# A change to a kernel

A Trainium2 kernel in raw Bass. Each change is traced through the code before it is run; then its result is given, and at the end why.

## The inputs

The reference program's inputs, by name, type and shape:

~~~text
r_dense_x: float32 [2048, 128]
ids: int32 [2048, 26]
tbl_0: float32 [12500, 128]
tbl_1: float32 [1250, 128]
tbl_2: float32 [12500, 128]
tbl_3: float32 [125000, 128]
tbl_4: float32 [12500, 128]
tbl_5: float32 [12500, 128]
tbl_6: float32 [1000, 128]
tbl_7: float32 [12500, 128]
tbl_8: float32 [1000, 128]
tbl_9: float32 [1250, 128]
tbl_10: float32 [12500, 128]
tbl_11: float32 [1000, 128]
tbl_12: float32 [1000, 128]
tbl_13: float32 [1000, 128]
tbl_14: float32 [1000, 128]
tbl_15: float32 [1250, 128]
tbl_16: float32 [1250, 128]
tbl_17: float32 [1250, 128]
tbl_18: float32 [1250, 128]
tbl_19: float32 [1250, 128]
tbl_20: float32 [1250, 128]
tbl_21: float32 [1000, 128]
tbl_22: float32 [1000, 128]
tbl_23: float32 [1250, 128]
tbl_24: float32 [1000, 128]
tbl_25: float32 [1000, 128]
W_top1: float32 [479, 512]
b_top1: float32 [512]
W_top2: float32 [512, 256]
b_top2: float32 [256]
W_top3: float32 [256, 1]
~~~

## The kernel

This version passes the check below.

~~~python
from contextlib import ExitStack
import numpy as np
import concourse.bass as bass
from concourse import mybir
from concourse.alu_op_type import AluOpType as ALU
ACT = mybir.ActivationFunctionType
F32 = mybir.dt.float32
F32R = mybir.dt.float32r
I32 = mybir.dt.int32
P = 128
B = 2048
D = 128
F = 26
TILES = B // P
CT = 2
CHUNKS = TILES // CT
CS = CT * P
Q = 32
QUADS = P // Q
ONE_HOT = [6, 8, 11, 12, 13, 14, 21, 22, 24, 25]
GATHERED = [f for f in range(F) if f not in ONE_HOT]
NO, NG = len(ONE_HOT), len(GATHERED)
ROWS = 1000
KT = 8
assert ROWS <= KT * P
DENSE = 26
ORDER = GATHERED + [DENSE] + ONE_HOT
NF = F + 1
GROUP = 4
GROUPS = [list(range(g, min(g + GROUP, NG))) for g in range(0, NG, GROUP)]
NGR = len(GROUPS)
GS = NF - 1
ROW_BUFS = 3
PK = (NF - 1) // 2
PAIRS = PK * NF
ZT = [(s, min(P, PAIRS - s)) for s in range(0, PAIRS, P)]
NZ = len(ZT)
FULL = sum(n == P for _, n in ZT)
H1, H2 = 512, 256
T1, T2 = H1 // P, H2 // P
MLP_USES = T1 + T2 + 1
RING = 16
UNITS = NO * KT
HALF = NO // 2
AHEAD = RING // KT
assert UNITS % RING == 0 and PAIRS == NF * (NF - 1) // 2 and AHEAD == 2 and KT % 2 == 0
TURNS = [("T", t, g) for t in range(CT) for g in range(NGR)]
FIRST = [("L", 0), TURNS[0], ("L", 1), TURNS[1], ("L", 2), ("L", 3), TURNS[2], ("L", 4), ("L", 5), TURNS[3],
         ("L", 6), ("L", 7), TURNS[4], ("L", 8), TURNS[5], ("L", 9), TURNS[6], TURNS[7]]
STEADY = [("L", 0), ("L", 1), ("L", 2), ("L", 3), TURNS[0], ("L", 4), TURNS[1], ("L", 5), TURNS[2], ("L", 6), TURNS[3],
          ("L", 7), TURNS[4], ("L", 8), TURNS[5], ("L", 9), TURNS[6], TURNS[7]]
FINAL = [("L", 0), ("L", 1), ("L", 2), ("L", 3), TURNS[0], ("L", 4), TURNS[1], ("L", 5), TURNS[2], ("L", 6), TURNS[3],
         ("L", 7), ("L", 8), ("L", 9), TURNS[4], TURNS[5], TURNS[6], TURNS[7]]
BANKS = 4
NU = len(STEADY)
assert NU == len(FIRST) == len(FINAL) == NO + CT * NGR
def use(c, what):
    order = FIRST if c == 0 else FINAL if c == CHUNKS - 1 else STEADY
    return c * NU + order.index(what)
def build(nc, t_, out):
    ctx = ExitStack()
    with ctx:
        def sb(name, shape, dt=F32):
            return ctx.enter_context(nc.sbuf_tensor(name, shape, dt))
        def pb(name, shape):
            return ctx.enter_context(nc.psum_tensor(name, shape, F32))
        def sem(name):
            return ctx.enter_context(nc.semaphore(name))
        gather_ids = sb("gather_ids", [P, TILES, NG], I32)
        rows = [sb(f"rows{b}", [P, NG, D]) for b in range(ROW_BUFS)]
        xt = sb("xt", [P, CS, NF])
        dense_x = sb("dense_x", [P, CS])
        ids = [sb(f"ids{h}", [P, HALF, CS], I32) for h in range(2)]
        ids_from = sb("ids_from", [P, NO, CS])
        onehot = sb("onehot", [P, RING, CS], F32R)
        table = sb("table", [P, NO, 2, KT, D], F32R)
        first_i = sb("first_i", [P, 1], I32)
        first = sb("first", [P, 1])
        ident = sb("ident", [P, P])
        lower = sb("lower", [P, PK, PK])
        zs = sb("zs", [P, GS, Q])
        packed = [sb(f"packed{t}", [P, PK, NF]) for t in range(CT)]
        zt = sb("zt", [P, NZ + 1, CS])
        h1 = sb("h1", [P, T1, CS])
        h2 = sb("h2", [P, T2, CS])
        w1 = sb("w1", [P, NZ + 1, H1])
        w2 = sb("w2", [P, T1, H2])
        cols = sb("cols", [P, T1 + T2 + T2])
        y = sb("y", [P, TILES])
        raw = [b[:, a:a + n, :].rearrange("p a s -> p (a s)").rearrange("p (k d) -> p k d", k=KT)
               for b, a, n in ((h1, 0, T1), (zt, 0, NZ + 1), (w1, 0, 2), (w1, 2, 2), (w2, 0, T1))]
        RAWS = len(raw)
        ps_tr = [pb(f"ps_tr{i}", [P, 512]) for i in range(BANKS)]
        ps_gram = pb("ps_gram", [P, Q, Q])
        ps_mlp = pb("ps_mlp", [P, 512])
        ps_zt = pb("ps_zt", [P, 512])
        s_gids = sem("s_gids")
        s_ids = [sem(f"s_ids{h}") for h in range(2)]
        s_from = sem("s_from")
        s_densex = sem("s_densex")
        s_densez = sem("s_densez")
        s_rows = [[sem(f"s_rows{b}_{g}") for g in range(NGR)] for b in range(ROW_BUFS)]
        s_raw = [sem(f"s_raw{j}") for j in range(NO)]
        s_w = sem("s_w")
        s_cols = sem("s_cols")
        s_out = sem("s_out")
        s_ident = sem("s_ident")
        s_const = sem("s_const")
        s_first = sem("s_first")
        s_high = sem("s_high")
        s_low = sem("s_low")
        s_unit = sem("s_unit")
        s_unit_used = sem("s_unit_used")
        s_tr = sem("s_tr")
        s_evac = sem("s_evac")
        s_xdense = sem("s_xdense")
        s_gram = sem("s_gram")
        s_zero = sem("s_zero")
        s_zs = sem("s_zs")
        s_pack1 = sem("s_pack1")
        s_packed = sem("s_packed")
        s_ztps = sem("s_ztps")
        s_zt = sem("s_zt")
        s_mlp = sem("s_mlp")
        s_act = sem("s_act")
        s_carrier = {e: sem(f"s_carrier_{e}") for e in ("dve", "pool", "sp")}
        def bank(c, what):
            return ps_tr[use(c, what) % BANKS]
        def mlp_bank(n):
            return (ps_mlp, ps_zt)[n % 2]
        block = ctx.enter_context(nc.Block())
        @block.sync
        def _(sp):
            def load_ids(c, h):
                if c > 0:
                    sp.wait_ge(s_from, (c - 1) * 2 + h + 1)
                    sp.sem_inc(s_carrier["sp"], 1)
                sp.dma_start(ids[h][:, :, :].rearrange("p a s -> p (a s)"),
                             t_["ids_onehot"][c * 2 + h:c * 2 + h + 1, :].to_broadcast([P, HALF * CS])
                             ).then_inc(s_ids[h], 16)
            def load_dense_x(c):
                if c > 0:
                    sp.wait_ge(s_xdense, c)
                    sp.sem_inc(s_carrier["sp"], 1)
                sp.dma_start(dense_x[:, :], t_["dense"][:, c * CS:(c + 1) * CS]).then_inc(s_densex, 16)
            def load_dense_z(c):
                if c > 0:
                    sp.wait_ge(s_mlp, (c - 1) * MLP_USES + T1)
                    sp.sem_inc(s_carrier["sp"], 1)
                sp.dma_start(zt[:, NZ, :], t_["dense"][:, c * CS:(c + 1) * CS]).then_inc(s_densez, 16)
            def load_raw(j):
                if j >= RAWS:
                    sp.wait_ge(s_low, j - RAWS + 1)
                sp.dma_start(raw[j % RAWS][:, :, :], t_[f"tbl_{ONE_HOT[j]}"].rearrange("(p k) d -> p k d", k=KT)
                             ).then_inc(s_raw[j], 16)
            sp.dma_start(gather_ids[:, :, :], t_["ids_gather"].rearrange("p (t f) -> p t f", t=TILES)).then_inc(s_gids, 16)
            load_ids(0, 0)
            for j in range(3):
                load_raw(j)
            load_ids(0, 1)
            for j in range(3, NO):
                load_raw(j)
            load_dense_x(0)
            for h in range(2):
                load_ids(1, h)
            sp.dma_start(cols[:, :], t_["cols"]).then_inc(s_cols, 16)
            sp.wait_ge(s_low, NO)
            load_dense_z(0)
            sp.dma_start(w1[:, 0:FULL, :], t_["w1"][0:FULL * P, :].rearrange("(k p) n -> p k n", p=P)).then_inc(s_w, 16)
            sp.dma_start(w1[0:ZT[-1][1], FULL, :], t_["w1"][FULL * P:PAIRS, :]).then_inc(s_w, 16)
            sp.dma_start(w1[:, NZ, :], t_["w1"][PAIRS:PAIRS + D, :]).then_inc(s_w, 16)
            sp.dma_start(w2[:, :, :], t_["W_top2"].rearrange("(k p) n -> p k n", p=P)).then_inc(s_w, 16)
            load_dense_x(1)
            for c in range(1, CHUNKS):
                if c + 1 < CHUNKS:
                    for h in range(2):
                        load_ids(c + 1, h)
                    load_dense_x(c + 1)
                load_dense_z(c)
            sp.wait_ge(s_act, (CHUNKS + 1) * MLP_USES)
            sp.dma_start(out.rearrange("(p t) o -> p (t o)", t=TILES), y[:, :]).then_inc(s_out, 16)
            sp.wait_ge(s_out, 16)
        @block.gpsimd
        def _(pool):
            def gather(n, g):
                if n >= ROW_BUFS:
                    pool.wait_ge(s_tr, (n - ROW_BUFS) * NGR + g + 1)
                    pool.sem_inc(s_carrier["pool"], 1)
                for r in GROUPS[g]:
                    pool.indirect_dma_start(
                        rows[n % ROW_BUFS][:, r, :], None, t_[f"tbl_{GATHERED[r]}"],
                        bass.IndirectOffsetOnAxis(ap=gather_ids[:, n, r:r + 1], axis=0)
                    ).then_inc(s_rows[n % ROW_BUFS][g], 16)
            pool.iota(first_i[:, :], pattern=[[0, 1]], base=0, channel_multiplier=-KT).then_inc(s_const, 1)
            pool.memset(ident[:, :], 0.0).then_inc(s_ident, 1)
            pool.memset(lower[:, :, :], 1.0).then_inc(s_const, 1)
            pool.wait_ge(s_ident, 1)
            pool.affine_select(out=ident[:, :], in_=ident[:, :], compare_op=ALU.not_equal, fill=1.0,
                               base=0, pattern=[[-1, P]], channel_multiplier=1).then_inc(s_ident, 1)
            pool.wait_ge(s_const, 2)
            pool.affine_select(out=lower[:, :, :], in_=lower[:, :, :], compare_op=ALU.is_gt, fill=0.0,
                               base=1, pattern=[[1, PK], [-1, PK]], channel_multiplier=0).then_inc(s_const, 1)
            pool.wait_ge(s_gids, 16)
            for n in range(TILES):
                for g in range(NGR):
                    gather(n, g)
        @block.vector
        def _(dve):
            def make_units(c, lo, hi):
                for u in range(lo, hi):
                    j, k = divmod(u, KT)
                    if u % (HALF * KT) == 0:
                        dve.wait_ge(s_from, c * 2 + (j // HALF + 1))
                    if u % 2 == 0 and c * UNITS + u >= RING:
                        dve.wait_ge(s_unit_used, (c * UNITS + u - RING) // 2 + 1)
                    nc.vector.tensor_scalar(onehot[:, u % RING, :], ids_from[:, j, :],
                                            float(k), None, ALU.is_equal).then_inc(s_unit, 1)
            def pack(c, t):
                dve.wait_ge(s_gram, c * CT + t + 1)
                if c * CT + t > 0:
                    dve.wait_ge(s_packed, c * CT + t)
                    dve.sem_inc(s_carrier["dve"], 1)
                nc.vector.transpose(zs[:, :, :], ps_gram[:, :, 0:GS].rearrange("p s g -> p g s")).then_inc(s_zs, 1)
                dve.wait_ge(s_zs, c * CT + t + 1)
                if c > 0:
                    dve.wait_ge(s_ztps, (c - 1) * CT + t + 1)
                nc.vector.tensor_copy(packed[t][:, :, :], zs[:, GS - 1:GS - 1 - PK:-1, NF - 1::-1][:, :, 0:NF]
                                      ).then_inc(s_pack1, 1)
                dve.wait_ge(s_pack1, c * CT + t + 1)
                dve.sem_inc(s_carrier["dve"], 1)
                nc.vector.copy_predicated(packed[t][:, :, 0:PK], lower[:, :, :].bitcast(I32), zs[:, 0:PK, 0:PK]
                                          ).then_inc(s_packed, 1)
            nc.vector.memset(ps_gram[:, :, :], 0.0).then_inc(s_zero, 1)
            dve.wait_ge(s_const, 1)
            nc.vector.tensor_copy(first[:, :], first_i[:, :]).then_inc(s_first, 1)
            for j in range(NO):
                dve.wait_ge(s_high, j + 1)
                nc.vector.tensor_tensor(table[:, j, 1, :, :], raw[j % RAWS][:, :, :],
                                        table[:, j, 0, :, :].bitcast(F32), ALU.subtract).then_inc(s_low, 1)
                make_units(0, j * KT, (j + 1) * KT)
            dve.wait_ge(s_const, 3)
            make_units(1, 0, RING)
            pack(0, 0)
            make_units(1, RING, 2 * RING)
            pack(0, 1)
            for c in range(1, CHUNKS - 1):
                make_units(c, 2 * RING, UNITS)
                make_units(c + 1, 0, RING)
                pack(c, 0)
                make_units(c + 1, RING, 2 * RING)
                pack(c, 1)
            make_units(CHUNKS - 1, 2 * RING, UNITS)
            for t in range(CT):
                pack(CHUNKS - 1, t)
        @block.scalar
        def _(act):
            def high(j):
                act.wait_ge(s_raw[j], 16)
                nc.scalar.copy(table[:, j, 0, :, :], raw[j % RAWS][:, :, :]).then_inc(s_high, 1)
            def shift_ids(c, h):
                act.wait_ge(s_ids[h], (c + 1) * 16)
                if c > 0:
                    act.wait_ge(s_unit, (c - 1) * UNITS + (h + 1) * (HALF * KT))
                nc.scalar.activation(ids_from[:, h * HALF:(h + 1) * HALF, :], ids[h][:, :, :], ACT.Identity,
                                     bias=first[:, :]).then_inc(s_from, 1)
            def evac_table(c, j):
                act.wait_ge(s_unit_used, (c * UNITS + (j + 1) * KT) // 2)
                nc.scalar.copy(xt[:, :, NG + 1 + j], bank(c, ("L", j))[:, 0:CS]).then_inc(s_evac, 1)
            def evac_dense(c):
                act.wait_ge(s_densex, (c + 1) * 16)
                if c > 0:
                    act.wait_ge(s_gram, c * CT)
                nc.scalar.copy(xt[:, :, NG], dense_x[:, :]).then_inc(s_xdense, 1)
            def evac_group(c, t, g):
                act.wait_ge(s_tr, (c * CT + t) * NGR + g + 1)
                n, a = len(GROUPS[g]), GROUPS[g][0]
                nc.scalar.copy(xt[:, t * P:(t + 1) * P, a:a + n].rearrange("p s f -> p f s"),
                               bank(c, ("T", t, g))[:, 0:n * P].rearrange("p (f s) -> p f s", f=n)).then_inc(s_evac, 1)
            def evac_zt(c, t):
                act.wait_ge(s_ztps, c * CT + t + 1)
                nc.scalar.copy(zt[:, 0:FULL, t * P:(t + 1) * P],
                               ps_zt[:, 0:FULL * P].rearrange("p (k s) -> p k s", k=FULL))
                nc.scalar.copy(zt[0:ZT[-1][1], FULL, t * P:(t + 1) * P],
                               ps_zt[0:ZT[-1][1], FULL * P:(FULL + 1) * P]).then_inc(s_zt, 1)
            def relu1(m, j, lo=0, n=CS):
                act.wait_ge(s_mlp, m * MLP_USES + j + 1)
                nc.scalar.activation(h1[:, j, lo:lo + n], mlp_bank(j)[:, 0:n], ACT.Relu, bias=cols[:, j:j + 1]
                                     ).then_inc(s_act, 1)
            def relu2(m, j, lo=0, n=CS):
                act.wait_ge(s_mlp, m * MLP_USES + T1 + j + 1)
                nc.scalar.activation(h2[:, j, lo:lo + n], mlp_bank(T1 + j)[:, 0:n], ACT.Relu,
                                     bias=cols[:, T1 + j:T1 + j + 1]).then_inc(s_act, 1)
            def keep_y(m, tile, n):
                act.wait_ge(s_mlp, m * MLP_USES + MLP_USES)
                nc.scalar.copy(y[:, tile:tile + n], mlp_bank(T1 + T2)[:, 0:n]).then_inc(s_act, 1)
            act.wait_ge(s_first, 1)
            shift_ids(0, 0)
            for j in range(3):
                high(j)
            shift_ids(0, 1)
            for what in FIRST:
                if what[0] == "L":
                    if what[1] + 3 < NO:
                        high(what[1] + 3)
                    evac_table(0, what[1])
                else:
                    evac_group(0, *what[1:])
                if what == ("L", 6):
                    evac_dense(0)
                    shift_ids(1, 0)
            shift_ids(1, 1)
            act.wait_ge(s_cols, 16)
            for c in range(1, CHUNKS - 1):
                evac_dense(c)
                evac_zt(c - 1, 0)
                evac_table(c, 0)
                evac_table(c, 1)
                evac_table(c, 2)
                evac_zt(c - 1, 1)
                evac_table(c, 3)
                evac_group(c, 0, 0)
                for i in range(T1):
                    relu1(c - 1, i)
                    evac_table(c, 4 + i)
                    evac_group(c, (i + 1) // NGR, (i + 1) % NGR)
                    if i == 1:
                        shift_ids(c + 1, 0)
                evac_table(c, 8)
                evac_group(c, 1, 1)
                evac_table(c, 9)
                relu2(c - 1, 0)
                shift_ids(c + 1, 1)
                evac_group(c, 1, 2)
                relu2(c - 1, 1)
                evac_group(c, 1, 3)
                keep_y(c - 1, (c - 1) * CT, CT)
            c = CHUNKS - 1
            evac_dense(c)
            evac_zt(c - 1, 0)
            evac_table(c, 0)
            evac_table(c, 1)
            evac_table(c, 2)
            evac_zt(c - 1, 1)
            evac_table(c, 3)
            evac_group(c, 0, 0)
            for i in range(T1):
                relu1(c - 1, i)
                evac_table(c, 4 + i)
                if i + 1 < NGR:
                    evac_group(c, 0, i + 1)
            evac_table(c, 8)
            evac_table(c, 9)
            for j in range(T2):
                relu2(c - 1, j)
            evac_group(c, 1, 0)
            keep_y(c - 1, (c - 1) * CT, CT)
            evac_zt(c, 0)
            evac_group(c, 1, 1)
            for j in range(T1):
                relu1(c, j, 0, P)
            evac_group(c, 1, 2)
            for j in range(T2):
                relu2(c, j, 0, P)
            keep_y(c, c * CT, 1)
            evac_group(c, 1, 3)
            evac_zt(c, 1)
            for j in range(T1):
                relu1(c + 1, j, P, P)
            for j in range(T2):
                relu2(c + 1, j, P, P)
            keep_y(c + 1, c * CT + 1, 1)
        @block.tensor
        def _(pe):
            def bank_free(c, what):
                if use(c, what) >= BANKS:
                    pe.wait_ge(s_evac, use(c, what) - BANKS + 1)
            def lookup(c, j):
                bank_free(c, ("L", j))
                if c == 0:
                    pe.wait_ge(s_low, j + 1)
                for k in range(KT):
                    if k % 2 == 0:
                        pe.wait_ge(s_unit, c * UNITS + j * KT + k + 2)
                    for part in range(2):
                        i = nc.tensor.matmul(bank(c, ("L", j))[:, 0:CS], table[:, j, part, k, :],
                                             onehot[:, (j * KT + k) % RING, :],
                                             start=(k == 0 and part == 0), stop=(k == KT - 1 and part == 1))
                    if k % 2 == 1:
                        i.then_inc(s_unit_used, 1)
            def turn(c, t, g):
                n = c * CT + t
                bank_free(c, ("T", t, g))
                pe.wait_ge(s_rows[n % ROW_BUFS][g], (n // ROW_BUFS + 1) * (16 * len(GROUPS[g])))
                for k, r in enumerate(GROUPS[g]):
                    i = nc.tensor.transpose(bank(c, ("T", t, g))[:, k * P:(k + 1) * P], rows[n % ROW_BUFS][:, r, :],
                                            ident[:, :])
                i.then_inc(s_tr, 1)
            def gram(c, t):
                pe.wait_ge(s_evac, max(use(c, ("L", NO - 1)), use(c, ("T", t, NGR - 1))) + 1)
                pe.wait_ge(s_xdense, c + 1)
                if c * CT + t > 0:
                    pe.wait_ge(s_zs, c * CT + t)
                else:
                    pe.wait_ge(s_zero, 1)
                for s in range(Q):
                    for q in range(QUADS):
                        x = t * P + q * Q + s
                        i = nc.tensor.matmul(ps_gram[q * Q:q * Q + GS, s, 0:GS], xt[:, x, 0:GS],
                                             xt[:, x, 1:NF], start=True, stop=True)
                i.then_inc(s_gram, 1)
            def turn_pairs(c, t):
                pe.wait_ge(s_packed, c * CT + t + 1)
                if t > 0:
                    pe.wait_ge(s_zt, c * CT + t)
                flat = packed[t][:, :, :].rearrange("p k i -> p (k i)")
                for k, (a, n) in enumerate(ZT):
                    i = nc.tensor.transpose(ps_zt[0:n, k * P:(k + 1) * P], flat[:, a:a + n], ident[:, :])
                i.then_inc(s_ztps, 1)
            def layer1(m, j, lo=0, n=CS, tiles=None):
                if j == 0:
                    pe.wait_ge(s_zt, m * CT + CT if tiles is None else tiles)
                    pe.wait_ge(s_densez, m * 16 + 16 if tiles is None else CHUNKS * 16)
                if j >= 2:
                    pe.wait_ge(s_act, m * MLP_USES + j - 1)
                for k in range(NZ + 1):
                    r = ZT[k][1] if k < NZ else D
                    i = nc.tensor.matmul(mlp_bank(j)[:, 0:n], w1[0:r, k, j * P:(j + 1) * P], zt[0:r, k, lo:lo + n],
                                         start=(k == 0), stop=(k == NZ))
                i.then_inc(s_mlp, 1)
            def layer2(m, j, lo=0, n=CS):
                pe.wait_ge(s_act, m * MLP_USES + T1)
                for k in range(T1):
                    i = nc.tensor.matmul(mlp_bank(T1 + j)[:, 0:n], w2[:, k, j * P:(j + 1) * P], h1[:, k, lo:lo + n],
                                         start=(k == 0), stop=(k == T1 - 1))
                i.then_inc(s_mlp, 1)
            def layer3(m, lo=0, n=CS):
                pe.wait_ge(s_act, m * MLP_USES + T1 + T2)
                for t in range(n // P):
                    for k in range(T2):
                        i = nc.tensor.matmul(mlp_bank(T1 + T2)[:, t:t + 1], h2[:, k, lo + t * P:lo + (t + 1) * P],
                                             cols[:, T1 + T2 + k:T1 + T2 + k + 1], start=(k == 0), stop=(k == T2 - 1))
                i.then_inc(s_mlp, 1)
            pe.wait_ge(s_ident, 2)
            for what in FIRST[:-2]:
                if what[0] == "L":
                    lookup(0, what[1])
                else:
                    turn(0, *what[1:])
            gram(0, 0)
            turn(0, 1, 2)
            turn(0, 1, 3)
            lookup(1, 0)
            lookup(1, 1)
            gram(0, 1)
            pe.wait_ge(s_cols, 16)
            pe.wait_ge(s_w, 16 * 4)
            for c in range(1, CHUNKS - 1):
                turn_pairs(c - 1, 0)
                lookup(c, 2)
                turn_pairs(c - 1, 1)
                lookup(c, 3)
                turn(c, 0, 0)
                for i in range(T1):
                    layer1(c - 1, i)
                    lookup(c, 4 + i)
                    turn(c, (i + 1) // NGR, (i + 1) % NGR)
                lookup(c, 8)
                turn(c, 1, 1)
                lookup(c, 9)
                layer2(c - 1, 0)
                gram(c, 0)
                turn(c, 1, 2)
                layer2(c - 1, 1)
                turn(c, 1, 3)
                lookup(c + 1, 0)
                layer3(c - 1)
                lookup(c + 1, 1)
                gram(c, 1)
            c = CHUNKS - 1
            turn_pairs(c - 1, 0)
            lookup(c, 2)
            turn_pairs(c - 1, 1)
            lookup(c, 3)
            turn(c, 0, 0)
            for i in range(T1):
                layer1(c - 1, i)
                lookup(c, 4 + i)
                if i + 1 < NGR:
                    turn(c, 0, i + 1)
            lookup(c, 8)
            lookup(c, 9)
            layer2(c - 1, 0)
            gram(c, 0)
            layer2(c - 1, 1)
            turn(c, 1, 0)
            layer3(c - 1)
            turn_pairs(c, 0)
            turn(c, 1, 1)
            for j in range(T1):
                layer1(c, j, 0, P, c * CT + 1)
            turn(c, 1, 2)
            for j in range(T2):
                layer2(c, j, 0, P)
            layer3(c, 0, P)
            turn(c, 1, 3)
            gram(c, 1)
            turn_pairs(c, 1)
            for j in range(T1):
                layer1(c + 1, j, P, P, c * CT + 2)
            for j in range(T2):
                layer2(c + 1, j, P, P)
            layer3(c + 1, P, P)
def pair_row(a, b):
    f, g = min(a, b), max(a, b)
    return f * NF - f * (f + 1) // 2 + (g - f - 1)
def kernel(**inputs):
    import concourse.bacc as bacc
    from concourse.bass_utils import run_bass_kernel_spmd
    nc = bacc.Bacc("TRN2", target_bir_lowering=False, num_devices=1)
    x = {name: np.ascontiguousarray(a) for name, a in inputs.items()}
    slots = [(i, k) if i < k else (NF - 1 - i, NF - k) for k in range(1, PK + 1) for i in range(NF)]
    perm = [pair_row(ORDER[f], ORDER[g]) for f, g in slots] + list(range(PAIRS, PAIRS + D))
    arrays = {name: x[name] for name in ["W_top2"] + [f"tbl_{f}" for f in GATHERED]}
    for f in ONE_HOT:
        arrays[f"tbl_{f}"] = np.concatenate([x[f"tbl_{f}"], np.zeros((KT * P - ROWS, D), np.float32)])
    arrays["w1"] = x["W_top1"][perm]
    arrays["cols"] = np.ascontiguousarray(np.concatenate(
        [x["b_top1"].reshape(T1, P), x["b_top2"].reshape(T2, P), x["W_top3"].reshape(T2, P)]).T)
    ids = x["ids"].reshape(P, TILES, F)
    arrays["dense"] = np.ascontiguousarray(x["r_dense_x"].reshape(P, TILES, D).transpose(2, 1, 0)).reshape(D, B)
    arrays["ids_gather"] = np.ascontiguousarray(ids[:, :, GATHERED]).reshape(P, TILES * NG)
    arrays["ids_onehot"] = np.ascontiguousarray(
        ids[:, :, ONE_HOT].reshape(P, CHUNKS, CT, NO).transpose(1, 3, 2, 0)).reshape(CHUNKS * 2, HALF * CS)
    t_ = {n: nc.dram_tensor(f"in_{n}", a.shape, mybir.dt.from_np(a.dtype), kind="ExternalInput").ap()
          for n, a in arrays.items()}
    out = nc.dram_tensor("out_y", (B, 1), F32, kind="ExternalOutput").ap()
    build(nc, t_, out)
    r = run_bass_kernel_spmd(nc, [{f"in_{n}": a for n, a in arrays.items()}], core_ids=[0])
    return r.results[0]["out_y"]
~~~

## The check

Each version is built for the chip and then run in the instruction-level simulator with its race detector on. The run must end, and the outputs must be finite and agree with the reference within bounds. A version can fail by a data race, a semaphore race, a deadlock, NaN or inf, wrong values, a read of memory that it has not written, or a refusal by the build. The simulator fills memory that was never written with NaN and refuses most reads of bytes that still belong to an earlier tile. The race detector takes semaphore waits and drains, with what follows from them, as order. Queue order serves between TensorE's matmuls and transposes, except in the row-tile case below; on another engine it does not order a compute instruction's write after an earlier compute instruction's read, whatever the distance. It also counts as data races, when nothing orders them, two engines on one PSUM bank and 32-partition quadrant, reads included; two matmuls from different row tiles of one tiling mode into one bank and quadrant; and two Pool instructions in which different Q7 cores both read or both write the same 16 partitions, the cores being counted from each operand's start partition. A wait on an engine's compute instruction covers its earlier compute instructions. Most reads of SBUF or PSUM bytes last written under another tensor's name are refused, padding included.

## Change 1, to the kernel above

~~~diff
--- before.py
+++ after.py
@@ -47,15 +47,14 @@
 TURNS = [("T", t, g) for t in range(CT) for g in range(NGR)]
 FIRST = [("L", 0), TURNS[0], ("L", 1), TURNS[1], ("L", 2), ("L", 3), TURNS[2], ("L", 4), ("L", 5), TURNS[3],
          ("L", 6), ("L", 7), TURNS[4], ("L", 8), TURNS[5], ("L", 9), TURNS[6], TURNS[7]]
-STEADY = [("L", 0), ("L", 1), ("L", 2), ("L", 3), TURNS[0], ("L", 4), TURNS[1], ("L", 5), TURNS[2], ("L", 6), TURNS[3],
-          ("L", 7), TURNS[4], ("L", 8), TURNS[5], ("L", 9), TURNS[6], TURNS[7]]
-FINAL = [("L", 0), ("L", 1), ("L", 2), ("L", 3), TURNS[0], ("L", 4), TURNS[1], ("L", 5), TURNS[2], ("L", 6), TURNS[3],
-         ("L", 7), ("L", 8), ("L", 9), TURNS[4], TURNS[5], TURNS[6], TURNS[7]]
+STEADY = [("L", 0), ("L", 1), ("L", 2), ("L", 3), ("L", 4), ("L", 5), TURNS[0], ("L", 6), TURNS[1], ("L", 7), TURNS[2],
+          ("L", 8), TURNS[3], ("L", 9), TURNS[4], TURNS[5], TURNS[6], TURNS[7]]
 BANKS = 4
+PARTS = 4
 NU = len(STEADY)
-assert NU == len(FIRST) == len(FINAL) == NO + CT * NGR
+assert NU == len(FIRST) == NO + CT * NGR
 def use(c, what):
-    order = FIRST if c == 0 else FINAL if c == CHUNKS - 1 else STEADY
+    order = FIRST if c == 0 else STEADY
     return c * NU + order.index(what)
 def build(nc, t_, out):
     ctx = ExitStack()
@@ -239,17 +238,14 @@
                                         table[:, j, 0, :, :].bitcast(F32), ALU.subtract).then_inc(s_low, 1)
                 make_units(0, j * KT, (j + 1) * KT)
             dve.wait_ge(s_const, 3)
-            make_units(1, 0, RING)
-            pack(0, 0)
-            make_units(1, RING, 2 * RING)
-            pack(0, 1)
-            for c in range(1, CHUNKS - 1):
-                make_units(c, 2 * RING, UNITS)
+            for c in range(CHUNKS - 1):
+                if c > 0:
+                    make_units(c, HALF * KT, UNITS)
                 make_units(c + 1, 0, RING)
                 pack(c, 0)
-                make_units(c + 1, RING, 2 * RING)
+                make_units(c + 1, RING, HALF * KT)
                 pack(c, 1)
-            make_units(CHUNKS - 1, 2 * RING, UNITS)
+            make_units(CHUNKS - 1, HALF * KT, UNITS)
             for t in range(CT):
                 pack(CHUNKS - 1, t)
         @block.scalar
@@ -268,8 +264,6 @@
                 nc.scalar.copy(xt[:, :, NG + 1 + j], bank(c, ("L", j))[:, 0:CS]).then_inc(s_evac, 1)
             def evac_dense(c):
                 act.wait_ge(s_densex, (c + 1) * 16)
-                if c > 0:
-                    act.wait_ge(s_gram, c * CT)
                 nc.scalar.copy(xt[:, :, NG], dense_x[:, :]).then_inc(s_xdense, 1)
             def evac_group(c, t, g):
                 act.wait_ge(s_tr, (c * CT + t) * NGR + g + 1)
@@ -310,60 +304,57 @@
                     shift_ids(1, 0)
             shift_ids(1, 1)
             act.wait_ge(s_cols, 16)
-            for c in range(1, CHUNKS - 1):
+            for c in range(1, CHUNKS):
+                act.wait_ge(s_gram, c * CT)
+                evac_table(c, 0)
+                evac_zt(c - 1, 0)
+                evac_table(c, 1)
                 evac_dense(c)
-                evac_zt(c - 1, 0)
-                evac_table(c, 0)
-                evac_table(c, 1)
                 evac_table(c, 2)
                 evac_zt(c - 1, 1)
                 evac_table(c, 3)
+                if c + 1 < CHUNKS:
+                    shift_ids(c + 1, 0)
+                evac_table(c, 4)
+                evac_table(c, 5)
                 evac_group(c, 0, 0)
-                for i in range(T1):
-                    relu1(c - 1, i)
-                    evac_table(c, 4 + i)
-                    evac_group(c, (i + 1) // NGR, (i + 1) % NGR)
-                    if i == 1:
-                        shift_ids(c + 1, 0)
+                relu1(c - 1, 0)
+                evac_table(c, 6)
+                evac_group(c, 0, 1)
+                evac_table(c, 7)
+                evac_group(c, 0, 2)
+                relu1(c - 1, 1)
                 evac_table(c, 8)
-                evac_group(c, 1, 1)
+                evac_group(c, 0, 3)
                 evac_table(c, 9)
-                relu2(c - 1, 0)
-                shift_ids(c + 1, 1)
-                evac_group(c, 1, 2)
-                relu2(c - 1, 1)
-                evac_group(c, 1, 3)
-                keep_y(c - 1, (c - 1) * CT, CT)
+                if c + 1 < CHUNKS:
+                    evac_group(c, 1, 0)
+                    relu1(c - 1, 2)
+                    shift_ids(c + 1, 1)
+                    evac_group(c, 1, 1)
+                    relu1(c - 1, 3)
+                    evac_group(c, 1, 2)
+                    relu2(c - 1, 0)
+                    evac_group(c, 1, 3)
+                    relu2(c - 1, 1)
+                    keep_y(c - 1, (c - 1) * CT, CT)
             c = CHUNKS - 1
-            evac_dense(c)
-            evac_zt(c - 1, 0)
-            evac_table(c, 0)
-            evac_table(c, 1)
-            evac_table(c, 2)
-            evac_zt(c - 1, 1)
-            evac_table(c, 3)
-            evac_group(c, 0, 0)
-            for i in range(T1):
-                relu1(c - 1, i)
-                evac_table(c, 4 + i)
-                if i + 1 < NGR:
-                    evac_group(c, 0, i + 1)
-            evac_table(c, 8)
-            evac_table(c, 9)
-            for j in range(T2):
-                relu2(c - 1, j)
+            relu1(c - 1, 2)
+            relu1(c - 1, 3)
             evac_group(c, 1, 0)
+            relu2(c - 1, 0)
+            evac_group(c, 1, 1)
+            relu2(c - 1, 1)
+            evac_group(c, 1, 2)
             keep_y(c - 1, (c - 1) * CT, CT)
+            evac_group(c, 1, 3)
             evac_zt(c, 0)
-            evac_group(c, 1, 1)
             for j in range(T1):
                 relu1(c, j, 0, P)
-            evac_group(c, 1, 2)
             for j in range(T2):
                 relu2(c, j, 0, P)
+            evac_zt(c, 1)
             keep_y(c, c * CT, 1)
-            evac_group(c, 1, 3)
-            evac_zt(c, 1)
             for j in range(T1):
                 relu1(c + 1, j, P, P)
             for j in range(T2):
@@ -395,23 +386,27 @@
                     i = nc.tensor.transpose(bank(c, ("T", t, g))[:, k * P:(k + 1) * P], rows[n % ROW_BUFS][:, r, :],
                                             ident[:, :])
                 i.then_inc(s_tr, 1)
-            def gram(c, t):
-                pe.wait_ge(s_evac, max(use(c, ("L", NO - 1)), use(c, ("T", t, NGR - 1))) + 1)
-                pe.wait_ge(s_xdense, c + 1)
-                if c * CT + t > 0:
-                    pe.wait_ge(s_zs, c * CT + t)
-                else:
-                    pe.wait_ge(s_zero, 1)
-                for s in range(Q):
+            def gram(c, t, part):
+                if part == 0:
+                    pe.wait_ge(s_evac, max(use(c, ("L", NO - 1)), use(c, ("T", t, NGR - 1))) + 1)
+                    pe.wait_ge(s_xdense, c + 1)
+                    if c * CT + t > 0:
+                        pe.wait_ge(s_zs, c * CT + t)
+                    else:
+                        pe.wait_ge(s_zero, 1)
+                for s in range(part * (Q // PARTS), (part + 1) * (Q // PARTS)):
                     for q in range(QUADS):
                         x = t * P + q * Q + s
                         i = nc.tensor.matmul(ps_gram[q * Q:q * Q + GS, s, 0:GS], xt[:, x, 0:GS],
                                              xt[:, x, 1:NF], start=True, stop=True)
-                i.then_inc(s_gram, 1)
+                if part == PARTS - 1:
+                    i.then_inc(s_gram, 1)
             def turn_pairs(c, t):
                 pe.wait_ge(s_packed, c * CT + t + 1)
                 if t > 0:
                     pe.wait_ge(s_zt, c * CT + t)
+                if t > 0 and c == CHUNKS - 1:
+                    pe.wait_ge(s_act, c * MLP_USES + T1 + T2)
                 flat = packed[t][:, :, :].rearrange("p k i -> p (k i)")
                 for k, (a, n) in enumerate(ZT):
                     i = nc.tensor.transpose(ps_zt[0:n, k * P:(k + 1) * P], flat[:, a:a + n], ident[:, :])
@@ -446,65 +441,81 @@
                     lookup(0, what[1])
                 else:
                     turn(0, *what[1:])
-            gram(0, 0)
+            gram(0, 0, 0)
+            gram(0, 0, 1)
             turn(0, 1, 2)
+            gram(0, 0, 2)
             turn(0, 1, 3)
+            gram(0, 0, 3)
             lookup(1, 0)
+            gram(0, 1, 0)
             lookup(1, 1)
-            gram(0, 1)
+            gram(0, 1, 1)
+            lookup(1, 2)
+            gram(0, 1, 2)
+            lookup(1, 3)
+            gram(0, 1, 3)
             pe.wait_ge(s_cols, 16)
             pe.wait_ge(s_w, 16 * 4)
-            for c in range(1, CHUNKS - 1):
+            for c in range(1, CHUNKS):
                 turn_pairs(c - 1, 0)
-                lookup(c, 2)
+                lookup(c, 4)
                 turn_pairs(c - 1, 1)
-                lookup(c, 3)
+                lookup(c, 5)
                 turn(c, 0, 0)
-                for i in range(T1):
-                    layer1(c - 1, i)
-                    lookup(c, 4 + i)
-                    turn(c, (i + 1) // NGR, (i + 1) % NGR)
+                layer1(c - 1, 0)
+                lookup(c, 6)
+                turn(c, 0, 1)
+                lookup(c, 7)
+                turn(c, 0, 2)
+                layer1(c - 1, 1)
                 lookup(c, 8)
-                turn(c, 1, 1)
+                turn(c, 0, 3)
                 lookup(c, 9)
-                layer2(c - 1, 0)
-                gram(c, 0)
-                turn(c, 1, 2)
-                layer2(c - 1, 1)
-                turn(c, 1, 3)
-                lookup(c + 1, 0)
-                layer3(c - 1)
-                lookup(c + 1, 1)
-                gram(c, 1)
+                if c + 1 < CHUNKS:
+                    turn(c, 1, 0)
+                    layer1(c - 1, 2)
+                    gram(c, 0, 0)
+                    turn(c, 1, 1)
+                    layer1(c - 1, 3)
+                    gram(c, 0, 1)
+                    turn(c, 1, 2)
+                    layer2(c - 1, 0)
+                    gram(c, 0, 2)
+                    turn(c, 1, 3)
+                    layer2(c - 1, 1)
+                    gram(c, 0, 3)
+                    lookup(c + 1, 0)
+                    gram(c, 1, 0)
+                    lookup(c + 1, 1)
+                    gram(c, 1, 1)
+                    layer3(c - 1)
+                    lookup(c + 1, 2)
+                    gram(c, 1, 2)
+                    lookup(c + 1, 3)
+                    gram(c, 1, 3)
             c = CHUNKS - 1
-            turn_pairs(c - 1, 0)
-            lookup(c, 2)
-            turn_pairs(c - 1, 1)
-            lookup(c, 3)
-            turn(c, 0, 0)
-            for i in range(T1):
-                layer1(c - 1, i)
-                lookup(c, 4 + i)
-                if i + 1 < NGR:
-                    turn(c, 0, i + 1)
-            lookup(c, 8)
-            lookup(c, 9)
+            layer1(c - 1, 2)
+            gram(c, 0, 0)
+            layer1(c - 1, 3)
+            gram(c, 0, 1)
+            turn(c, 1, 0)
             layer2(c - 1, 0)
-            gram(c, 0)
+            gram(c, 0, 2)
+            turn(c, 1, 1)
             layer2(c - 1, 1)
-            turn(c, 1, 0)
+            gram(c, 0, 3)
+            turn(c, 1, 2)
             layer3(c - 1)
+            turn(c, 1, 3)
             turn_pairs(c, 0)
-            turn(c, 1, 1)
             for j in range(T1):
                 layer1(c, j, 0, P, c * CT + 1)
-            turn(c, 1, 2)
+                gram(c, 1, j)
             for j in range(T2):
                 layer2(c, j, 0, P)
+            turn_pairs(c, 1)
             layer3(c, 0, P)
-            turn(c, 1, 3)
-            gram(c, 1)
-            turn_pairs(c, 1)
             for j in range(T1):
                 layer1(c + 1, j, P, P, c * CT + 2)
             for j in range(T2):
~~~

### Trace

1. The hunks, in order.
- Constants: `STEADY` reordered, `FINAL` gone, `PARTS = 4`; this sets the `ps_tr` bank and `s_evac` numbering.
- DVE: `make_units` split at `HALF * KT` = 40 (`onehot`, `s_unit`, `s_unit_used`, `s_from`).
- `evac_dense`: its `s_gram` wait removed (`xt`).
- ACT: loop runs to `CHUNKS`, with one `act.wait_ge(s_gram, c * CT)` at the top; relus, shifts and evacuations moved; in the tail `evac_zt(c, 1)` now precedes `keep_y(c, c * CT, 1)`.
- PE: `gram` in four parts, `turn_pairs` gains an `s_act` wait, and the sequence is reordered, tail included.

2. Numbers: CHUNKS 8, NU 18, UNITS 80, MLP_USES 7, T1 4, T2 2. `STEADY` indices: L0 to L5 are 0 to 5, T0 6, L6 7, T1 8, L7 9, T2 10, L8 11, T3 12, L9 13, T4 to T7 14 to 17. Does each queue follow this? PE issues L0 to L3 in the previous trip, then L4, L5, turn(0,0), L6, turn(0,1), L7, turn(0,2), L8, turn(0,3), L9 and turns (1,0) to (1,3). ACT evacuates the same list. In chunk 7 the last four groups lie after the loop, still in order. The `s_evac` counts match.

3. Can the onehot ring block? In `make_units(1, 16, 40)`, u=38 waits for (80+38-16)/2+1 = 52 pairs: 40 from chunk 0 and 12 from L(1,0) to L(1,2). All three are issued before `gram(0, 1, 3)`, which the following `pack(0, 1)` needs. L(1,0) and L(1,1) use units 0 to 15, made before `pack(0, 0)`. L(1,2) and L(1,3) use 16 to 31, made after that pack, which needs only `gram(0, 0, 3)`, issued earlier. L(1,4) uses units up to 39, made before `pack(0, 1)`; L(1,5) comes after `turn_pairs(0, 1)`. No cycle. A middle trip, c=3, has the same offsets, and the last `make_units(7, 40, 80)` follows `pack(6, 1)`.

4. Is `ids_from` overwritten early? `shift_ids(c+1, 0)` waits for `s_unit` c*80+40; those units exist before `pack(c-1, 1)`. `shift_ids(c+1, 1)` waits for c*80+80, whose last units need L(c,7) used. PE passed L7 before `layer1(c - 1, 2)`. SP: `load_ids(c+1, h)` may sit behind `load_dense_z(c-1)`, which wants `layer1(c-2, 3)` from the earlier PE trip. It is available.

5. Does the lost wait in `evac_dense` expose `xt`? `act.wait_ge(s_gram, c * CT)` stands ahead of `evac_table(c, 0)` and everything after it in each trip c=1..7. At c=1 it needs 2, from `gram(0, 1, 3)`, and PE waits for nothing from ACT's trip 1 before issuing that. L(1,3) needs evacuation index 17 of chunk 0, which ACT performs before its loop. Closed.

6. The split `gram`. Part 0 takes the evacuation, dense and `s_zs` waits; parts 1 to 3 follow on the same queue. While `gram(c, 0, ...)` reads xt samples 0 to 127, ACT writes groups (1,g) into 128 to 255. For t=0 the wait is 18c+14, covering L9 and T3. For t=1 it is 18c+18. `ps_gram` for t=1 is written only after `s_zs` shows the DVE transpose done, and `s_gram` rises on part 3 alone. Closed.

7. MLP banks in the steady trips: `ps_mlp` has uses 0, 2, 4, 6 and `ps_zt` has 1, 3, 5. `layer1(c-1, 0)` must follow the `keep_y(c-2)` read of `ps_mlp`. Its wait is `s_zt` >= (c-1)*2+2, raised by `evac_zt(c-1, 1)`, issued on ACT after that `keep_y`. By the check's rule a wait on an engine's compute instruction covers its earlier compute instructions. Uses 2 and 3 wait for relus 0 and 1, layer 2 for all four, layer 3 for both relu2. `turn_pairs(c, 0)` follows `layer3(c-1)`, whose `s_act` wait includes relu2(1) on `ps_zt`.

8. Tail before the second half tile. `layer1(6, 2)` and `(6, 3)`, layer 2 and layer 3 have matching ACT calls. `keep_y(6)` precedes `evac_zt(7, 0)`, so `layer1(7, 0, 0, P, 15)`, waiting for `s_zt` 15, is ordered after it. `gram(7, 1, j)` for j=0..3 fits PARTS. It needs `s_zs` 15 and `s_evac` 144; `evac_group(7, 1, 3)` precedes the `evac_zt(7, 0)` on ACT. No cycle.

9. `turn_pairs(7, 1)` writes `ps_zt` before layer 3. Could relu2(7, 1) still be reading it? The added wait is `c * MLP_USES + T1 + T2` = 49+6 = 55, relu2(7, 1)'s increment. Closed for `ps_zt`.

10. The moved `evac_zt(7, 1)`. ACT now issues relu2(7,1) (`s_act` 55), `evac_zt(7, 1)` (`s_zt` 16), then `keep_y(7, 14, 1)`, which waits for `s_mlp` 56, reads `ps_mlp[:, 0:1]` and makes `s_act` 56. PE issues `turn_pairs(7, 1)`, `layer3(7, 0, P)` into `ps_mlp` (`s_mlp` 56), then `layer1(8, 0, P, P, 16)` into `ps_mlp[:, 0:128]`. What holds that last write behind the read?

11. `layer1` at j=0 waits for `s_zt` >= 16 and `s_densez` >= 128. The first is raised by `evac_zt(7, 1)`, which now comes before `keep_y(7)`, so it no longer covers it. The second is a DMA gated by `s_mlp` 46. The `s_act` wait in `layer1` starts at j=2 (57), too late for j=0. The last `s_act` value PE has seen is 55. In the old order `keep_y` stood before `evac_zt(c, 1)`, and `s_zt` 16 carried the ordering.

12. So PE writes the `ps_mlp` bank, all quadrants, with nothing ordering it after ACT's read there. The Trainium skill's PSUM page says a TensorE write beside a ScalarE read in one bank and quadrant raises a collision, with no arbitration. `keep_y` may start when `layer3` ends, just as the next matmul can start.

13. Remaining tail: relu1(8) and relu2(8) write the P: halves of h1 and h2, disjoint from tile 14's reads. `evac_zt(7, 1)` writes samples 128 to 255 of zt, last read by layer1(6), which relu1(6, 3) waited for.

14. Weighing: no hang, unwritten read or build refusal appears. The unordered pair `keep_y(7)` and `layer1(8, 0)` exists on every schedule. The forecast is a data race on `ps_mlp` near the end of the run.

Verdict before the run: it fails with a data race (chance of passing: 4 in 100).

### Result

The version failed with a data race.

~~~text
PsumBankConflict: PSUM bank conflict (core 0): PE WRITE(ps_mlp) and the earlier Activation READ(ps_mlp) both use PSUM bank 6, partitions 0-31, and nothing orders them: the earlier instruction is Activation instruction #266 and engine PE is only synchronized with Activation instructions through #265.
Prior Instruction I-2739 : ACT TensorCopy wait:S[s_mlp]>=56 out=[dt.float32@y_set+14:[[16, 128], [1, 1]]] in=[dt.float32@ps_mlp_set:[[512, 128], [1, 1]]]  update:S[s_act]++1
Current Instruction I-7278 :  PE Matmult wait:S[s_densez]>=128 out=[dt.float32@ps_mlp_set:[[512, 128], [1, 128]]] in=[dt.float32@zt_set+128:[[1024, 128], [1, 128]], dt.float32@w1_set:[[2048, 128], [1, 128]]] start_tensor_calc=True stop_tensor_calc=False tile_size=(128, 128) tile_position=(0, 0) 
~~~

## Trying a fix

Steps 10 to 12 found this fault. PE I-7278 is `layer1(8, 0)` behind `s_densez` 128; ACT I-2739, instruction #266, is `keep_y(7, 14, 1)` behind `s_mlp` 56. PE is synchronized only through #265, and a repair must supply the wait for `s_act` 56.

~~~diff
--- before.py
+++ after.py
@@ -517,4 +517,5 @@
             turn_pairs(c, 1)
             layer3(c, 0, P)
+            pe.wait_ge(s_act, (c + 1) * MLP_USES)
             for j in range(T1):
                 layer1(c + 1, j, P, P, c * CT + 2)
~~~

With c=7 the new wait is for `s_act` 56, the increment of `keep_y(7, 14, 1)`, so the write to `ps_mlp` follows its read. That read needs only `s_mlp` 56 from `layer3(7, 0, P)`, which PE issues before the wait, and `evac_zt(7, 1)` needs only the earlier `turn_pairs(7, 1)`; no cycle arises. The moved evacuation stays in place. The rest of the last half tile has its own waits, so a hidden second fault is a small risk. Chance of passing: 95 in 100.

The patched version passed the check.

The run confirms that the added wait closes the reported pair and that no second fault hid behind it; the patched version was not run on a chip. It cures the fault, giving up only the overlap of that copy with the next matmul into its bank. "a repair must supply the wait for `s_act` 56" is too strict: putting `keep_y(c, c * CT, 1)` back before `evac_zt(c, 1)` would let `s_zt` 16 carry the order, at the price of part of the change.

## Why change 1 failed

The deciding rule is the check's: two engines on one PSUM bank and quadrant need an order. Before the change, `keep_y` stood ahead of `evac_zt(c, 1)` on ACT, and a wait on an engine's compute instruction covers its earlier compute instructions.

A chip could be harmed too: the Trainium skill's PSUM page says that such a collision can corrupt the read, and the matmul also overwrites the column being copied.

The trace in hindsight. The forecast was right. Steps 10 and 11 decided it, and the message names the pair that they found.

Step 6 is false for chunk 0: "For t=0 the wait is 18c+14". Chunk 0 uses `FIRST`, where `("L", 9)` has index 15 and `TURNS[3]` index 9, so that wait is 16. The value 18c+14 holds for chunks 1 to 7, and the step's conclusion stands.

The patched version differs from the failing one only by the added wait, so in the simulator its pass also settles the doubts about the ring, `xt`, the split `gram` and a deadlock.

To carry over. When a consumer's read is moved behind another instruction on its engine, recheck every wait elsewhere that covered the read only through that other instruction's semaphore, especially the first reuse of a shared PSUM bank in a hand-written tail.
